# A change to a kernel

A Trainium2 kernel in raw Bass. Each change is traced through the code before it is run; then its result is given, and at the end why.

## The inputs

From the reference program:

~~~python
kernel_name = 'mk_hybrid_d1_jaxref_r8_3c020f'
~~~

The reference program's inputs, by name, type and shape:

~~~text
L0_attn_a_hidden_states: float32 [4, 512, 128]
L0_attn_a_rms1_w: float32 [128]
L0_attn_a_rms2_w: float32 [128]
L0_attn_a_in_proj_w: float32 [128, 512]
L0_attn_a_conv_w: float32 [256, 1, 4]
L0_attn_a_conv_b: float32 [256]
L0_attn_a_x_proj_w: float32 [256, 96]
L0_attn_a_dt_proj_w: float32 [64, 256]
L0_attn_a_dt_proj_b: float32 [256]
L0_attn_a_A_log: float32 [256, 16]
L0_attn_a_D_skip: float32 [256]
L0_attn_a_out_proj_w: float32 [256, 128]
L0_attn_a_router_w: float32 [128, 8]
L0_attn_a_Wg: float32 [8, 128, 512]
L0_attn_a_Wu: float32 [8, 128, 512]
L0_attn_a_Wd: float32 [8, 512, 128]
L0_attn_b_W_dq: float32 [64, 128]
L0_attn_b_W_uq: float32 [128, 64]
L0_attn_b_W_dkv: float32 [64, 128]
L0_attn_b_W_uk: float32 [128, 64]
L0_attn_b_W_uv: float32 [128, 64]
L0_attn_b_W_o: float32 [128, 128]
L0_ffn_w_gate: int32 [384, 128]
L0_ffn_w_up: int32 [384, 128]
L0_ffn_w_down: int32 [128, 384]
~~~

## The kernel

This version passes the check below. Parts that the changes do not touch are left out, as marked.

~~~python
from contextlib import ExitStack
import concourse.bass as bass
from concourse import mybir
F32 = mybir.dt.float32
BF16 = mybir.dt.bfloat16
F32R = mybir.dt.float32r
I32 = mybir.dt.int32
U32 = mybir.dt.uint32
ALU = mybir.AluOpType
ACT = mybir.ActivationFunctionType
AX = mybir.AxisListType.X
P = 128
EPS = 1e-5
NEG = -1.0e38
class Chain:
    def __init__(self, eng, sem):
        self.eng, self.sem, self.n = eng, sem, 0
    def link(self, ins):
        self.n += 1
        ins.then_inc(self.sem, 1)
        self.eng.wait_ge(self.sem, self.n)
def build(nc, x_in, rms1_w, rms2_w, in_proj_w, conv_w, conv_b, x_proj_w, dt_proj_w, dt_proj_b,
          A_log, D_skip, out_proj_w, router_w, Wg, Wu, Wd, W_dq, W_uq, W_dkv, W_uk, W_uv, W_o,
          w_gate, w_up, w_down, out):
    NB, L, D = x_in.shape
    NT = NB * L // P
    TB = L // P
    DI = in_proj_w.shape[1] // 2
    CT = DI // P
    NS = A_log.shape[1]
    DC = conv_w.shape[2]
    RK = dt_proj_w.shape[0]
    NE, _, FF = Wg.shape
    FT = FF // P
    HID = w_gate.shape[0]
    HT = HID // P
    QL, KVL = W_dq.shape[0], W_dkv.shape[0]
    NH, HS = 16, D // 16
    HG = 4
    HB = 2
    HL = HB * L
    QS = float(HS) ** -0.5
    DQ = 1.0 / 127.0
# ... lines 44 to 47 left out
    with ctx:
        def sb(name, shape, dt=F32):
            return ctx.enter_context(nc.sbuf_tensor(name, shape, dt))
        def sem(name):
            return ctx.enter_context(nc.semaphore(name))
        ps = ctx.enter_context(nc.psum_tensor("ps", [P, 8, 512], F32))
        def bank(k, n=1):
            return ps[:, k, :] if n == 1 else ps[:, k:k + n, :]
        x = sb("x", [P, NT, D])
        r = sb("r", [P, NT, D])
        nb = sb("nb", [P, 2, TB, D])
        xT = sb("xT", [P, 2, L])
        stats = sb("stats", [P, NT, 6])
        mv = sb("mv", [P, NT, 2])
        small = sb("small", [P, 4, NT])
        ident = sb("ident", [P, P])
        cmask = sb("cmask", [P, L])
        identb = sb("identb", [P, P], BF16)
        kmask = sb("kmask", [P, P], BF16)
        neghalf = sb("neghalf", [P, NT])
        moew = sb("moew", [P, 2, 3, FF])
        wgT = sb("wgT", [P, HID])
        wuT = sb("wuT", [P, HID])
        wdT = sb("wdT", [P, HT, D])
        mT = sb("mT", [P, D])
        vx = sb("vx", [P, D])
        w1c = sb("w1c", [P, 1])
        w2c = sb("w2c", [P, 1])
        rw = sb("rw", [P, NE])
        wtok = sb("wtok", [P, NT, NE])
        iota8 = sb("iota8", [P, NE])
        wqq = sb("wqq", [P, D])
        m8 = sb("m8", [P, NT])
        ARENA = 32 * 1024
        arena = sb("arena", [P, ARENA])
        at = [0]
        LATE = 4 * CT * HL
        with nc.sbuf_tensor("late", [P, LATE], F32) as late:
            pass
        w_hi = sb("w_hi", [P, 2, 2, FF], F32R)
        w_lo = sb("w_lo", [P, 2, 2, FF], F32R)
        x_hi = sb("x_hi", [P, NB, L], F32R)
        x_lo = sb("x_lo", [P, NB, L], F32R)
        def late_carve(first, shape):
            n = 1
            for d in shape:
                n *= d
            names = " ".join(f"a{i}" for i in range(len(shape)))
            return late[:, first:first + n].rearrange(f"p ({names}) -> p {names}",
                                                      **{f"a{i}": d for i, d in enumerate(shape)})
        def carve(shape, dt=F32):
            n = 1
            for s in shape:
                n *= s
            words = n if dt != BF16 else n // 2
            a = arena[:, at[0]:at[0] + words]
            at[0] += words
            assert at[0] <= ARENA, at[0]
            if dt != F32:
                a = a.bitcast(dt)
            names = " ".join(f"a{i}" for i in range(len(shape)))
            if len(shape) == 1:
                return a
            return a.rearrange(f"p ({names}) -> p {names}", **{f"a{i}": s for i, s in enumerate(shape)})
# ... lines 112 to 124 left out
        h2T = carve([NB, L])
# ... lines 126 to 159 left out
        QR = 7 * HS
        MR = QR + 3
        SL = 3
# ... lines 163 to 172 left out
        assert at[0] >= moe_from
        qp = carve([2, 3, L], BF16)
        mrow = carve([2, L], BF16)
        junk = late_carve(14 * L, [2, L])
        assert 16 * L <= LATE
        rs = carve([TB, NH])
        yn = carve([TB, D])
        fsg = carve([2, L])
        xA = carve([L])
        xE = carve([L])
        at[0] = max(at[0], moe_to)
        kz = carve([SL, 2, NH // 2, L], BF16)
        vv = carve([NB, TB, NH, 32])
        fhh = moew
        s_x = [sem(f"x_loaded{b}") for b in range(NB)]
        s_w = sem("mamba_weights_loaded")
        s_aw = sem("attn_ffn_weights_loaded")
        s_out = sem("out_stored")
        s_dch = sem("dve_chain")
        s_ach = sem("act_chain")
        s_pch = sem("pool_chain")
        s_const = sem("constants_ready")
        s_dconst = sem("dve_constants_ready")
        s_wflt = sem("ffn_weights_float")
# ... lines 197 to 245 left out
        s_wh = sem("expert_rounded")
        s_ws = sem("expert_split")
        s_hs = sem("moe_input_split")
        s_hm = sem("hidden_ready")
        s_dn = sem("down_done")
        s_acc = sem("expert_added")
        s_fn = sem("ffn_normalised")
        s_ft = sem("ffn_transposed")
        s_fxT = sem("ffn_xT_ready")
        s_fg = sem("ffn_gate_done")
        s_fu = sem("ffn_up_done")
        s_fs = sem("ffn_silu_done")
        s_fh = sem("ffn_hidden_ready")
        s_fd = sem("ffn_down_done")
        s_fa = sem("ffn_added")
        s_an = sem("attn_normalised")
        s_at = sem("attn_transposed")
        s_axT = sem("attn_xT_ready")
        s_aq = sem("attn_qk_done")
# ... lines 265 to 268 left out
        s_qk = [[sem(f"{w}_rows_placed{b}") for w in "qk"] for b in range(NB)]
# ... lines 270 to 280 left out
        s_ot = sem("o_copied")
        s_ott = sem("o_transposed")
        s_yn = sem("attn_divided")
        s_ya = sem("attn_added")
        block = ctx.enter_context(nc.Block())
        def wait(eng, s, n):
            if not isinstance(n, int) or n > 0:
                eng.wait_ge(s, n)
        def tiles(b):
            return slice(TB * b, TB * b + TB)
        max_rows = bank(7).bitcast(BF16)[0:6 * (NH // 4), 0:L]
        def ffn_input(p, b):
            return (xT[:, 0, :], xT[:, 1, :], xE[:, 0:L], xT[:, 0, :])[b] if p else h2T[:, b, :]
        def o_bank(b, qt):
            return 6 if b == NB - 1 and qt % 2 else 7
        def tiles_of(h):
            return slice(2 * TB * h, 2 * TB * h + 2 * TB)
        def mamba_in(h, c):
            return h2T[:, HB + c, :] if h else xT[:, c, :]
        loads = [(w1c[:, :], rms1_w.rearrange("(p o) -> p o", o=1)),
                 (w2c[:, :], rms2_w.rearrange("(p o) -> p o", o=1)),
                 (ipw[:, :], in_proj_w), (dtw[0:RK, :], dt_proj_w), (rw[:, :], router_w),
# ... lines 303 to 308 left out
        def turn(rows, cols=P):
            turn.n += 1
            return ps[0:rows, (turn.n - 1) % 4, 0:cols]
# ... lines 312 to 323 left out
                 (turn(KVL), auk[:, 0:KVL], aqqT[:, :], False, akT[0:KVL, :], n0 + 4),
                 (turn(KVL), auv[:, 0:KVL], aoT[:, :], False, av[0:KVL, :], n0 + 2),
                 (turn(P), adkv[0:KVL, :], akT[0:KVL, :], False, mT[:], n0 + 5),
                 (turn(P), adkv[0:KVL, :], av[0:KVL, :], False, vx[:], n0 + 6)]
        NPREP = len(prep)
        turns = (((0, 0, 0), (0, 2, P)), ((1, 0, 0), (1, 2, P)), ((0, 1, 0), (1, 1, 2 * P)), ((0, 3, 0),), ((1, 3, 0),))
        TURNS = len(turns)
        PAIRS, UNITS, LAG = NH // 2, (NH // 4) * TB, 2
        HP = PAIRS // 2
        uses = {"qk": "qk_rest", "o_turn": "o_add"}
        PATTERN = (("maxima", 0, "use", "maxima", 1, "maxima", "values", "short"),
                   (0, "use", "maxima", 1, "maxima", "values", "short"))
        steps, later, use = [], [], []
        for a in range(NB * PAIRS + HP + LAG):
            b, j = divmod(a, PAIRS)
            for n in range(1, NB):
                if a == max(0, PAIRS * n - 10):
                    later += [("norm", n), None, ("normalise", n), ("turn", n), ("qk", n, 0), ("qk", n, 1), ("vals", n)]
            turn_n = 0
# ... lines 343 to 368 left out
                            if short[0] in uses:
                                use = [(uses[short[0]],) + short[1:]]
            if b < NB and j % HP == HP - 1:
                steps.append(("split_max", b, j // HP))
                later = [None, ("place_max", b, j // HP)] + later
        steps.append(("values", NB * UNITS - 1))
        steps += use
        last = NB - 1
        in_moe = {(NB + 1, 2): [("f_norm", 0, 0)], (NB + 1, 3): [("f_normalise", 0, 0)], (NB + 2, 1): [("f_turn", 0, 0)],
                  (NB + 2, 2): [("f_norm", 0, 1)], (NB + 2, 3): [("f_normalise", 0, 1)], (NB + 3, 1): [("f_turn", 0, 1)],
                  (NB + 3, 2): [("f_norm", 0, 2)], (NB + 3, 3): [("f_normalise", 0, 2)]}
        before = [[("f_turn", 0, 2), ("f_norm", 0, 3)], [("o_turn", last, 0), ("o_turn", last, 1)] + later]
        in_ffn = [{(0, 0): [("f_normalise", 0, 3)], (0, 2): [("f_turn", 0, 3)], (1, 1): [("norm", 0)],
                   (1, 2): [("normalise", 0)], (2, 0): [("turn", 0)], (2, 1): [("qk", 0, 0), ("qk_rest", 0, 0)],
                   (2, 2): [("qk", 0, 1), ("qk_rest", 0, 1)], (3, 0): [("vals", 0)]},
                  {(0, 0): [("o_add", last, 0), ("o_turn", last, 2), ("o_add", last, 1)],
                   (0, 1): [("o_turn", last, 3), ("o_add", last, 2)], (0, 2): [("o_add", last, 3), ("f_norm", 1, 3)],
                   (1, 0): [("f_normalise", 1, 3)], (1, 1): [("f_turn", 1, 3)]}]
        whole = [event for events in in_moe.values() for event in events]
        for p in range(2):
            whole += before[p] + [event for events in in_ffn[p].values() for event in events] + (steps if p == 0 else [])
        def attend(parts, events):
            for name, *args in events:
                if name in parts:
                    parts[name](*args)
        @block.sync
        def _(sp):
# ... lines 396 to 429 left out
            def place_zeros(b):
                for r in range(2):
                    sp.dma_start(qq[64 * r + QR:64 * r + 64, b % SL, :, :],
                                 zeror[0:64 - QR, :].unsqueeze(1).to_broadcast([64 - QR, PAIRS, L])
                                 ).then_inc(s_qz[b], 16)
            def place(b, w, parts):
                g = b % SL
                for n, part in enumerate(((0, 0, 1, 0, 2, 1, 1), (0, 1, 0, 2, 0, 1, 2))[w]):
                    if part in parts:
                        for r in range(2):
                            rows = slice(64 * r + HS * n, 64 * r + HS * n + HS)
                            sp.dma_start(kz[rows, g, r, :, :] if w else qq[rows, g, :, :],
                                         qp[64 * r:64 * r + 64, w, part, :]).then_inc(s_qk[b][w], 16)
            def place_first(b, w):
                if b >= SL:
                    sp.wait_ge(s_s2, 2 * UNITS * (b - SL + 1))
                if w == 0 and b:
                    place_zeros(b)
                sp.wait_ge(s_qh, 2 * b + w + 1)
                place(b, w, (0,))
            def place_rest(b, w):
                sp.wait_ge(s_qp, 2 * (2 * b + w) + 2)
                place(b, w, (1, 2))
# ... lines 453 to 459 left out
        def _(pool):
            G = nc.gpsimd
# ... lines 462 to 480 left out
            def powers(col, width):
                asked[0] += 1
                pool.wait_ge(s_var, asked[0])
                G.tensor_tensor(small[:, 2, col:col + width], small[:, 1, col:col + width],
                                neghalf[:, col:col + width], ALU.pow).then_inc(s_rstd, 1)
# ... lines 486 to 513 left out
            def norm(b):
                powers(TB * b, TB)
            def add_output(b, qt):
                pool.wait_ge(s_yn, b * TB + qt + 1)
                G.tensor_tensor(x[:, TB * b + qt, :], x[:, TB * b + qt, :], yn[:, qt, :], ALU.add).then_inc(s_ya, 1)
            def split_qk(b, w):
                n = 2 * b + w
                pool.wait_ge(s_qr, n + 1)
                if b:
                    pool.wait_ge(s_qk[b - 1][w], 16 * 14)
                G.tensor_copy(qp[:, w, 1, :], qr[:, w, :]).then_inc(s_qp, 1)
                pool.wait_ge(s_qp, 2 * n + 1)
                G.tensor_tensor(qp[:, w, 2, :], qr[:, w, :], qp[:, w, 1, :], ALU.subtract).then_inc(s_qp, 1)
            def split_max(b, q):
                k, n = b % 2, 2 * b + q
                pool.wait_ge(s_mx, (2 * b + q + 1) * HP * TURNS)
                wait(pool, s_mt, n - 3)
                js = slice(HP * q, HP * q + HP)
                src, rest = nm[:, k, :, :, js], nr[:, k, :, :, js]
                first, second, third = (m3[:, k, q, :, :, c, :] for c in range(3))
                ch.link(G.tensor_copy(first, src))
                ch.link(G.tensor_tensor(rest, src, first, ALU.subtract))
                ch.link(G.tensor_copy(second, rest))
                G.tensor_tensor(third, rest, second, ALU.subtract).then_inc(s_m3, 1)
# ... lines 538 to 540 left out
        def _(act):
            S = nc.scalar
# ... lines 543 to 548 left out
            def mamba_input(h, c, k):
                act.wait_ge(s_tr, HB * h + c + 1)
                S.activation(mamba_in(h, c), bank(k), ACT.Copy, scale=w1c[:, 0:1]).then_inc(s_xT, 1)
            for c in range(HB):
                mamba_input(0, c, c)
            def moe_input(h):
                for c in range(HB):
                    b = HB * h + c
                    act.wait_ge(s_tr2, b + 1)
                    S.activation(h2T[:, b, :], bank(4 + c), ACT.Copy, scale=w2c[:, 0:1]).then_inc(s_h2T, 1)
            def logits(h):
                act.wait_ge(s_rt, h + 1)
                S.copy(wtok[:, tiles_of(h), :],
                       ps[:, 7 * h, 0:2 * TB * NE].rearrange("p (t e) -> p t e", e=NE)).then_inc(s_rx, 1)
            for h in range(HB):
                if h:
                    act.wait_ge(s_op, HB * h)
                for c in range(HB):
                    b = HB * h + c
                    banks = ((2, 3, 4, 5), (6, 7, 0, 1))[c]
                    for e in range(CT):
                        act.wait_ge(s_ip, 4 * b + e + 1)
                        S.copy(xip[:, c, e, 4:4 + L], bank(banks[e])).then_inc(s_xi, 1)
                    for e in range(CT):
                        act.wait_ge(s_ip, 4 * b + 2 + e + 1)
                        S.activation(zs[:, e, c * L:c * L + L], bank(banks[2 + e]), ACT.Silu).then_inc(s_zs, 1)
                for c in range(HB):
                    b = HB * h + c
                    for e, (done, src) in enumerate(((s_cv, bank((2, 6)[c])), (s_cd, v[:, c, 1, :]))):
                        act.wait_ge(done, b + 1)
                        S.activation(xc[:, e, c * L:c * L + L], src, ACT.Silu,
                                     bias=convb[:, e:e + 1]).then_inc(s_xc, 1)
# ... lines 581 to 588 left out
                for c in range(HB):
                    b = HB * h + c
                    act.wait_ge(s_pj, b + 1)
                    S.copy(dts[0:RK, c, :], ps[0:RK, (4, 0)[c], :]).then_inc(s_dts, 1)
                S.preload_act_table_set("natural_log_exp_and_others")
                for c in range(HB):
# ... lines 595 to 598 left out
                with act.Fori(0, NS // 2) as pair:
                    n0 = pair * 2
                    for k in range(2):
                        n = n0 + (h * NS + k)
                        act.wait_ge(s_bps, n + 1)
                        act.wait_ge(s_dbx, 2 * n + 2)
                        S.copy(bs[:, k, :].rearrange("p (c l) -> p c l", c=HB), bank(6, 2)).then_inc(s_bs, 1)
                        for e in range(CT):
                            act.wait_ge(s_scan, 2 * n + e + 1)
# ... lines 608 to 612 left out
            for n, (src, _, _, _, dst, _) in enumerate(prep):
                act.wait_ge(s_wp, n + 1)
                if n in (NPREP - 2, NPREP - 6):
                    S.activation(dst.rearrange("p (r d j) -> p j r d", r=2, d=HS),
                                 src.rearrange("p (j r d) -> p j r d", r=2, d=HS), ACT.Copy,
                                 scale=QS if n == NPREP - 2 else 1.0).then_inc(s_wpc, 1)
                else:
                    S.copy(dst, src).then_inc(s_wpc, 1)
            moe_input(HB - 1)
            logits(HB - 1)
# ... lines 623 to 625 left out
            def turn(b):
                act.wait_ge(s_at, b + 1)
                wait(act, s_av, b)
                S.copy(xA[:, 0:L], bank(7)).then_inc(s_axT, 1)
            def first_part(b, w):
                act.wait_ge(s_aq, 2 * b + w + 1)
                if b:
                    act.wait_ge(s_qk[b - 1][w], 16 * 14)
                S.copy(qp[:, w, 0, :], bank(7)).then_inc(s_qh, 1)
            def vals(b):
                act.wait_ge(s_av, b + 1)
                act.wait_ge(s_pad, 3)
                S.copy(vv[:, b, :, :, 0:HS], bank(7).rearrange("p (t h d) -> p t h d", t=TB, d=HS)).then_inc(s_vv, 1)
            def place_max(b, q):
                n = 2 * b + q
                act.wait_ge(s_mt, n + 1)
                if b:
                    act.wait_ge(s_mp[b - 1][q], 32)
                S.copy(mrow[0:6 * HP, q, :], max_rows).then_inc(s_mr, 1)
                act.wait_ge(s_mr, n + 1)
                for r in range(2):
                    act.dma_start(qq[64 * r + QR:64 * r + MR, b % SL, HP * q:HP * q + HP, :],
                                  mrow[3 * HP * r:3 * HP * (r + 1), q, :]).then_inc(s_mp[b][q], 16)
            def exps(c, q):
                kt = c % TB
                if q == 0:
                    wait(act, s_pv, c - 1)
                act.wait_ge(s_s2, 2 * c + q + 1)
                S.activation(pt[:, c % 2, 2 * q:2 * q + 2, kt * P:L], ps[:, 2 * q:2 * q + 2, kt * P:L],
                             ACT.Exp).then_inc(s_ex, 1)
            def outputs(c):
                if c % TB == TB - 1:
                    b, n = c // UNITS, c // TB
                    act.wait_ge(s_pv, c + 1)
                    wait(act, s_ott, b * TB)
                    S.copy(ot[:, n % 4, :], bank(6)).then_inc(s_ot, 1)
            def f_turn(p, b):
                act.wait_ge(s_ft, p * NB + b + 1)
                S.copy(ffn_input(p, b), bank(6 + p)).then_inc(s_fxT, 1)
            parts = dict(f_turn=f_turn, turn=turn, qk=first_part, vals=vals, place_max=place_max, scores=exps, values=outputs)
            def experts(e0, more):
                for j in range(2 * NB):
                    for f in range(FT):
                        m = e0 * (NB * FT) + (j * FT + f)
                        act.wait_ge(s_g, m + 1)
                        act.wait_ge(s_hm, m + 1)
                        S.activation(sg[:, f % 2, :], bank(f % 2), ACT.Silu).then_inc(s_sg, 1)
                        if not more and (j, f) in in_moe:
                            attend(parts, in_moe[j, f])
# ... lines 675 to 677 left out
            def ffn(p):
                attend(parts, before[p])
                for b in range(NB):
                    for f in range(HT):
                        m = (p * NB + b) * HT + f
                        act.wait_ge(s_fg, m + 1)
                        wait(act, s_fh, m - 1)
                        S.activation(fsg[:, m % 2, :], bank(m % 2), ACT.Silu, scale=DQ).then_inc(s_fs, 1)
                        attend(parts, in_ffn[p].get((b, f), []))
# ... lines 687 to 692 left out
        def _(dve):
            V = nc.vector
            ch = Chain(dve, s_dch)
            count = {"var": 0}
            def moments(src, b, n=TB):
                t0 = TB * b
                for j in range(n):
                    last = V.bn_stats(stats[:, t0 + j, :], src[:, t0 + j, :])
                ch.link(last)
                for j in range(n):
                    last = V.bn_aggr(mv[:, t0 + j, :], stats[:, t0 + j, :])
                ch.link(last)
            def power(n):
                count["var"] += 1
                n.then_inc(s_var, 1)
                dve.wait_ge(s_rstd, count["var"])
            def normalise(dst, src, t, rcol):
                return V.tensor_scalar(dst, src, mv[:, t, 0:1], rcol, ALU.subtract, ALU.mult)
            for c in range(HB):
# ... lines 712 to 749 left out
            def split_input(b):
                dve.wait_ge(s_h2T, b + 1)
                ch.link(V.tensor_copy(x_hi[:, b, :], h2T[:, b, :]))
                V.tensor_tensor(x_lo[:, b, :], h2T[:, b, :], x_hi[:, b, :].bitcast(F32),
                                ALU.subtract).then_inc(s_hs, 1)
            def split_expert(e, k):
                dve.wait_ge(s_mw[k], (e - k) * 24 + 48)
                w, hi, lo = (a[:, k, 0:2, :].rearrange("p w f -> p (w f)") for a in (moew, w_hi, w_lo))
                V.tensor_copy(hi, w).then_inc(s_wh, 1)
                dve.wait_ge(s_wh, e + 1)
                V.tensor_tensor(lo, w, hi.bitcast(F32), ALU.subtract).then_inc(s_ws, 1)
            input_norm(1)
            for h in range(HB):
                for c in range(HB):
# ... lines 764 to 767 left out
                    for k in range(1, DC):
                        dve.wait_ge(s_cc, (DC - 1) * b + k)
                        V.scalar_tensor_tensor(acc, xip[:, c, 1, 1 + k:1 + k + L], convw[:, 1, k:k + 1], acc,
                                               ALU.mult, ALU.add).then_inc(s_cd if k == DC - 1 else s_cc, 1)
                for c in range(HB):
                    b = HB * h + c
# ... lines 774 to 845 left out
            V.tensor_tensor(wtok[:, :, :], wtok[:, :, :], m8[:, :].unsqueeze(2).to_broadcast([P, NT, NE]),
                            ALU.subtract).then_inc(s_rs2, 1)
            split_input(2)
            dve.wait_ge(s_re, 1)
# ... lines 850 to 867 left out
            def experts(e0, more):
                def hidden(j, f):
                    m = e0 * (NB * FT) + (j * FT + f)
                    dve.wait_ge(s_sg, m + 1)
                    dve.wait_ge(s_u2, m + 1)
                    if f == 0:
                        dve.wait_ge(s_dn, e0 * NB + j + 7)
                    V.tensor_tensor(hh[:, j % 2, f, :], sg[:, f % 2, :], bank(2 + f % 2), ALU.mult).then_inc(s_hm, 1)
                def add(j):
                    b = j % NB
                    dve.wait_ge(s_dn, e0 * NB + j + 9)
                    for t in range(TB):
                        last = V.scalar_tensor_tensor(r[:, TB * b + t, :], ps[:, 4 + j % 2, t * P:t * P + P],
                                                      wtok[:, TB * b + t, bass.ds(e0 + j // NB, 1)],
                                                      r[:, TB * b + t, :], ALU.mult, ALU.add)
                    last.then_inc(s_acc, 1)
                for j in range(2 * NB):
                    for f in range(FT):
                        hidden(j, f)
                        if f == 1 and j:
                            add(j - 1)
                        if not more and (j, f) in in_moe:
                            attend(parts, in_moe[j, f])
                    if j % NB == 1:
                        if j < NB:
                            split_expert(e0 + 1, 1)
                        elif more:
                            split_expert(e0 + 2, 0)
                add(2 * NB - 1)
            ln_n = [0]
            def layernorm_start(b):
                sl = slice(TB * b, TB * b + TB)
                moments(x, b)
                count["var"] += 1
                V.tensor_scalar(small[:, 1, sl], mv[:, sl, 1], EPS, None, ALU.add).then_inc(s_var, 1)
            def layernorm_end(b, k, done):
                dve.wait_ge(s_rstd, count["var"])
                for j in range(TB):
                    t = TB * b + j
                    last = normalise(nb[:, k, j, :], x[:, t, :], t, small[:, 2, t:t + 1])
                last.then_inc(done, 1)
            turned = [(s_tr2, NB)]
            def norm(b):
                dve.wait_ge(s_fa, b + 1)
                layernorm_start(b)
            def f_norm(p, b):
                if p == 0:
                    dve.wait_ge(s_acc, 2 + (NE - 1) * NB + b + 1)
                    ch.link(V.tensor_tensor(x[:, tiles(b), :], x[:, tiles(b), :], r[:, tiles(b), :], ALU.add))
                else:
                    dve.wait_ge(s_ya, TB * (b + 1))
                layernorm_start(b)
            def normalise_block(b):
                dve.wait_ge(*turned[0])
                layernorm_end(b, b % 2, s_an)
                turned[0] = (s_at, b + 1)
            def f_normalise(p, b):
                dve.wait_ge(*turned[0])
                layernorm_end(b, b % 2, s_fn)
                turned[0] = (s_ft, p * NB + b + 1)
            def rest_part(b, w):
                dve.wait_ge(s_qh, 2 * b + w + 1)
                wait(dve, s_qp, 2 * (2 * b + w - 2) + 2)
                V.tensor_tensor(qr[:, w, :], bank(7), qp[:, w, 0, :], ALU.subtract).then_inc(s_qr, 1)
            def maxima(b, j, n):
                m = (b * PAIRS + j) * TURNS + n
                dve.wait_ge(s_s1, m + 1)
                if b >= 2 and j == n == 0:
                    dve.wait_ge(s_m3, 2 * b - 2)
                wait(dve, s_mx, m - 1)
                for r, qt, col in turns[n]:
                    w = (qt + 1) * P
# ... lines 940 to 943 left out
                last.then_inc(s_mx, 1)
            def finish(b, qt):
                n = b * TB + qt + 1
                dve.wait_ge(s_ott, n)
                o = bank(o_bank(b, qt)).rearrange("p (h w) -> p h w", w=32)
                V.reciprocal(rs[:, qt, :], o[:, :, HS]).then_inc(s_rs, 1)
                dve.wait_ge(s_rs, n)
                wait(dve, s_ya, n - TB)
                V.tensor_tensor(yn[:, qt, :].rearrange("p (h d) -> p h d", d=HS), o[:, :, 0:HS],
                                rs[:, qt, :].unsqueeze(2).to_broadcast([P, NH, HS]), ALU.mult).then_inc(s_yn, 1)
            parts = dict(norm=norm, normalise=normalise_block, f_norm=f_norm, f_normalise=f_normalise, qk_rest=rest_part, maxima=maxima, o_add=finish)
            with dve.Fori(0, NE // 2 - 1) as pair:
                experts(pair * 2, True)
            experts(NE - 2, False)
            def ffn(p):
                def hid(b, f):
                    m = (p * NB + b) * HT + f
                    dve.wait_ge(s_fs, m + 1)
                    dve.wait_ge(s_fu, m + 1)
                    if f == 0:
                        wait(dve, s_fd, p * NB + b - 1)
                    V.tensor_tensor(fhh[:, b % 2, f, :], fsg[:, m % 2, :], bank(2 + m % 2), ALU.mult).then_inc(s_fh, 1)
                def add(b):
                    q = p * NB + b
                    dve.wait_ge(s_fd, q + 1)
                    V.scalar_tensor_tensor(x[:, tiles(b), :], bank(4 + b % 2).rearrange("p (j d) -> p j d", j=TB),
                                           DQ * DQ, x[:, tiles(b), :], ALU.mult, ALU.add).then_inc(s_fa, 1)
# ... lines 971 to 983 left out
        def _(pe):
            T = nc.tensor
            def mm(o, l, rr, start=True, stop=True):
                return T.matmul(o, l, rr, start=start, stop=stop)
            pe.wait_ge(s_const, 2)
            def turn_input(h, c, k):
                pe.wait_ge(s_nb, HB * h + c + 1)
                for j in range(TB):
                    last = T.transpose(ps[:, k, j * P:j * P + P], nb[:, c, j, :], ident[:])
                last.then_inc(s_tr, 1)
            for c in range(HB):
                turn_input(0, c, c)
            def prepare():
                pe.wait_ge(s_wflt, 1)
                pe.wait_ge(s_aw, 16 * 9)
                for n, (o, l, rr, turned, _, need) in enumerate(prep):
                    wait(pe, s_wpc, max(need, n - 3))
                    (T.transpose(o, l, rr) if turned else mm(o, l, rr)).then_inc(s_wp, 1)
                pe.wait_ge(s_wpc, NPREP)
            def turn_h2(h):
                for c in range(HB):
                    b = HB * h + c
                    pe.wait_ge(s_h2, b + 1)
                    for j in range(TB):
                        last = T.transpose(ps[:, 4 + c, j * P:j * P + P], nb[:, c, j, :], ident[:])
                    last.then_inc(s_tr2, 1)
            def router(h):
                pe.wait_ge(s_h2T, HB * h + HB)
                for c in range(HB):
                    for j in range(TB):
                        t = c * TB + j
                        last = mm(ps[:, 7 * h, t * NE:t * NE + NE], h2T[:, HB * h + c, j * P:j * P + P], rw[:])
                last.then_inc(s_rt, 1)
            pe.wait_ge(s_w, 16 * len(loads))
            pe.wait_ge(s_dconst, 1)
            for h in range(HB):
# ... lines 1020 to 1022 left out
                for c in range(HB):
                    banks = ((2, 3, 4, 5), (6, 7, 0, 1))[c]
                    for m in range(4):
                        mm(bank(banks[m]), ipw[:, m * P:m * P + P], mamba_in(h, c)).then_inc(s_ip, 1)
                for c in range(HB):
                    b = HB * h + c
# ... lines 1029 to 1055 left out
                for c in range(HB):
                    b = HB * h + c
                    pe.wait_ge(s_dts, b + 1)
                    for e in range(CT):
                        mm(bank((2, 6)[c] + e), dtw[0:RK, e * P:e * P + P], dts[0:RK, c, :]).then_inc(s_dtp, 1)
                pe.wait_ge(s_v, HB * h + HB)
                pe.wait_ge(s_bc3, HB * h + HB)
                def ysum(k, e, stop):
                    for c in range(HB):
                        last = mm(bank(2 * e + c), ident[:], hC[:, k, e, c * L:c * L + L], start=False, stop=stop)
                    last.then_inc(s_ys, 1)
                def row(n):
                    return sel[0:96, bass.ds(n, 1), :].rearrange("p o q -> p (o q)")
                def spread_b(n):
                    pe.wait_ge(s_bs, n + h * NS)
                    for c in range(HB):
                        last = mm(bank(6 + c), row(n), bc3[0:96, c * L:c * L + L])
                    last.then_inc(s_bps, 1)
                def state(n, k):
                    gn = n + h * NS
                    pe.wait_ge(s_hc, 2 * gn + 2)
                    for c in range(HB):
                        last = mm(bank(4 + c), row(n + NS), bc3[0:96, c * L:c * L + L])
                    last.then_inc(s_cps, 1)
                    for e in range(CT):
                        ysum(1 - k, e, False)
# ... lines 1082 to 1112 left out
            def experts(e0, more):
                def gate_up(j, f):
                    k, b = j // NB, j % NB
                    m = e0 * (NB * FT) + (j * FT + f)
                    fs = slice(f * P, f * P + P)
                    if k == f == 0:
                        pe.wait_ge(s_hs, b + 1)
                    pe.wait_ge(s_hm, m + 1)
                    for i, done in enumerate((s_g, s_u2)):
                        o = bank(2 * i + f % 2)
                        mm(o, w_hi[:, k, i, fs], x_hi[:, b, :], True, False)
                        mm(o, w_hi[:, k, i, fs], x_lo[:, b, :], False, False)
                        mm(o, w_lo[:, k, i, fs], x_hi[:, b, :], False, True).then_inc(done, 1)
                def down(j):
                    k = j // NB
                    pe.wait_ge(s_hm, e0 * (NB * FT) + (j * FT + FT + 2))
                    pe.wait_ge(s_acc, e0 * NB + j + 1)
                    for t in range(TB):
                        for f in range(FT):
                            last = mm(ps[:, 4 + j % 2, t * P:t * P + P], hh[:, j % 2, f, t * P:t * P + P],
                                      moew[:, k, 2, f * P:f * P + P], start=(f == 0), stop=(f == FT - 1))
                    last.then_inc(s_dn, 1)
                for j in range(2 * NB):
                    if j % NB == 0:
                        pe.wait_ge(s_ws, e0 + (j // NB + 1))
                    for f in range(FT):
                        gate_up(j, f)
                        if f == 0 and j:
                            down(j - 1)
                        if not more and (j, f) in in_moe:
                            attend(parts, in_moe[j, f])
                down(2 * NB - 1)
            bank7_read = [[]]
            def bank7(reader, count):
                for s, n in bank7_read[0]:
                    pe.wait_ge(s, n)
                bank7_read[0] = list(zip(reader, count))
            def turn(b):
                pe.wait_ge(s_an, b + 1)
                bank7((s_axT,), (b + 1,))
                for j in range(TB):
                    last = T.transpose(ps[:, 7, j * P:j * P + P], nb[:, b % 2, j, :], ident[:])
                last.then_inc(s_at, 1)
            def qk(b, w):
                bank7((s_qh, s_qr), (2 * b + w + 1,) * 2)
                pe.wait_ge(s_axT, b + 1)
                mm(bank(7), (wqq, mT)[w][:], xA[:, 0:L]).then_inc(s_aq, 1)
            def vals(b):
                bank7((s_vv,), (b + 1,))
                for j in range(TB):
                    last = mm(ps[:, 7, j * P:j * P + P], xA[:, j * P:j * P + P], vx[:])
                last.then_inc(s_av, 1)
            def maxima(b, j, n):
                if j == n == 0:
                    for w in range(2):
                        pe.wait_ge(s_qk[b][w], 16 * 14)
                    pe.wait_ge(s_qz[b], 32)
                m = (b * PAIRS + j) * TURNS + n
                wait(pe, s_mx, m - 1)
                for r, qt, col in turns[n]:
                    w = (qt + 1) * P
                    last = mm(ps[:, 4 + m % 2, col:col + w], qq[:, b % SL, j, qt * P:qt * P + P],
                              kz[:, b % SL, r, j, 0:w])
                last.then_inc(s_s1, 1)
            def place_max(b, q):
                n = 2 * b + q
                pe.wait_ge(s_m3, n + 1)
                bank7((s_mr,), (n + 1,))
                for qt in range(TB):
                    last = T.transpose(max_rows[:, qt * P:qt * P + P],
                                       m3[:, b % 2, q, qt, :, :, :].rearrange("p r c j -> p (r c j)"), identb[:])
                last.then_inc(s_mt, 1)
            def scores(c, q):
                b, u, kt = c // UNITS, c // TB % 4, c % TB
                if c % (UNITS // 2) == 0 and q == 0:
                    pe.wait_ge(s_mp[b][u // 2], 32)
                wait(pe, s_ex, 2 * (c - 1) + q + 1)
                for r in range(2):
                    mm(ps[:, 2 * q + r, kt * P:L], kz[:, b % SL, r, 2 * u + q, kt * P:kt * P + P],
                       qq[:, b % SL, 2 * u + q, kt * P:L], stop=False)
                for r in range(2):
                    last = mm(ps[:, 2 * q + r, kt * P:kt * P + P], identb[:], kmask[:], start=False)
                last.then_inc(s_s2, 1)
            def values(c):
                b, u, kt = c // UNITS, c // TB % 4, c % TB
                pe.wait_ge(s_ex, 2 * c + 2)
                if kt == 0:
                    wait(pe, s_ot, c // TB)
                for g in range(4):
                    last = mm(ps[32 * g:32 * g + 32, 6, kt * P:L], vv[:, b, kt, 4 * u + g, :],
                              pt[:, c % 2, g, kt * P:L], start=(kt == 0), stop=(kt == TB - 1))
                last.then_inc(s_pv, 1)
            def finish(b, qt):
                pe.wait_ge(s_ot, 4 * (b + 1))
                if o_bank(b, qt) == 7:
                    bank7((s_yn,), (b * TB + qt + 1,))
                elif qt > 1:
                    pe.wait_ge(s_yn, b * TB + qt - 1)
                for u in range(4):
                    last = T.transpose(ps[:, o_bank(b, qt), u * P:u * P + P], ot[:, u, qt * P:qt * P + P], ident[:])
                last.then_inc(s_ott, 1)
            def f_turn(p, b):
                pe.wait_ge(s_fn, p * NB + b + 1)
                if p:
                    bank7((s_fxT,), (p * NB + b + 1,))
                else:
                    wait(pe, s_fxT, b)
                for j in range(TB):
                    last = T.transpose(ps[:, 6 + p, j * P:j * P + P], nb[:, b % 2, j, :], ident[:])
                last.then_inc(s_ft, 1)
            parts = dict(f_turn=f_turn, turn=turn, qk=qk, vals=vals, maxima=maxima, place_max=place_max, scores=scores,
                         values=values, o_turn=finish)
            with pe.Fori(0, NE // 2 - 1) as pair:
                experts(pair * 2, True)
            experts(NE - 2, False)
            pe.wait_ge(s_hm, 2 + NE * NB * FT)
            def ffn(p):
                def gate_up(b, f):
                    m = (p * NB + b) * HT + f
                    wait(pe, s_fh, m - 1)
                    mm(bank(m % 2), wgT[:, f * P:f * P + P], ffn_input(p, b)).then_inc(s_fg, 1)
                    mm(bank(2 + m % 2), wuT[:, f * P:f * P + P], ffn_input(p, b)).then_inc(s_fu, 1)
                def down(b):
                    q = p * NB + b
                    pe.wait_ge(s_fh, q * HT + HT)
                    if q == 0:
                        pe.wait_ge(s_acc, 2 + NE * NB)
                    wait(pe, s_fa, q - 1)
                    for t in range(TB):
                        for f in range(HT):
                            last = mm(ps[:, 4 + b % 2, t * P:t * P + P], fhh[:, b % 2, f, t * P:t * P + P],
                                      wdT[:, f, :], start=(f == 0), stop=(f == HT - 1))
                    last.then_inc(s_fd, 1)
                attend(parts, before[p])
                for b in range(NB):
                    pe.wait_ge(s_fxT, p * NB + b + 1)
                    for f in range(HT):
                        gate_up(b, f)
                        if f == 0 and b:
                            down(b - 1)
                        attend(parts, in_ffn[p].get((b, f), []))
                down(NB - 1)
            ffn(0)
            pe.wait_ge(s_fa, NB)
            pe.wait_ge(s_pad, 3)
# ... lines 1258 to 1260 left out
_INS = ["hidden_states", "rms1_w", "rms2_w", "in_proj_w", "conv_w", "conv_b", "x_proj_w", "dt_proj_w",
        "dt_proj_b", "A_log", "D_skip", "out_proj_w", "router_w", "Wg", "Wu", "Wd"]
_INS = ["L0_attn_a_" + n for n in _INS] + ["L0_attn_b_" + n for n in
                                           ("W_dq", "W_uq", "W_dkv", "W_uk", "W_uv", "W_o")]
_INS += ["L0_ffn_" + n for n in ("w_gate", "w_up", "w_down")]
_SHAPE = (4, 512, 128)
def kernel(**inputs):
# ... lines 1268 to 1273 left out
    for name in _INS:
        a = _np.ascontiguousarray(inputs[name])
        arrays[f"in_{name}"] = a
        args.append(nc.dram_tensor(f"in_{name}", a.shape, _mybir.dt.from_np(a.dtype), kind="ExternalInput").ap())
    out = nc.dram_tensor("out_0", _SHAPE, _mybir.dt.float32, kind="ExternalOutput").ap()
# ... lines 1279 to 1282 left out
~~~

## The check

Each version is built for the chip and then run in the instruction-level simulator with its race detector on. The run must end, and the outputs must be finite and agree with the reference within bounds. A version can fail by a data race, a semaphore race, a deadlock, NaN or inf, wrong values, a read of memory that it has not written, or a refusal by the build. The simulator fills memory that was never written with NaN and refuses most reads of bytes that still belong to an earlier tile. The race detector takes semaphore waits and drains, with what follows from them, as order. Queue order serves between TensorE's matmuls and transposes, except in the row-tile case below; on another engine it does not order a compute instruction's write after an earlier compute instruction's read, whatever the distance. It also counts as data races, when nothing orders them, two engines on one PSUM bank and 32-partition quadrant, reads included; two matmuls from different row tiles of one tiling mode into one bank and quadrant; and two Pool instructions in which different Q7 cores both read or both write the same 16 partitions, the cores being counted from each operand's start partition. A wait on an engine's compute instruction covers its earlier compute instructions. Most reads of SBUF or PSUM bytes last written under another tensor's name are refused, padding included.

## Change 1, to the kernel above

~~~diff
--- before.py
+++ after.py
@@ -66,8 +66,8 @@
         kmask = sb("kmask", [P, P], BF16)
         neghalf = sb("neghalf", [P, NT])
         moew = sb("moew", [P, 2, 3, FF])
-        wgT = sb("wgT", [P, HID])
-        wuT = sb("wuT", [P, HID])
+        wgT = sb("wgT", [P, HID], F32R)
+        wuT = sb("wuT", [P, HID], F32R)
         wdT = sb("wdT", [P, HT, D])
         mT = sb("mT", [P, D])
         vx = sb("vx", [P, D])
@@ -179,7 +179,6 @@
         yn = carve([TB, D])
         fsg = carve([2, L])
         xA = carve([L])
-        xE = carve([L])
         at[0] = max(at[0], moe_to)
         kz = carve([SL, 2, NH // 2, L], BF16)
         vv = carve([NB, TB, NH, 32])
@@ -252,6 +251,7 @@
         s_fn = sem("ffn_normalised")
         s_ft = sem("ffn_transposed")
         s_fxT = sem("ffn_xT_ready")
+        s_fxl = sem("ffn_xT_split")
         s_fg = sem("ffn_gate_done")
         s_fu = sem("ffn_up_done")
         s_fs = sem("ffn_silu_done")
@@ -289,8 +289,6 @@
         def tiles(b):
             return slice(TB * b, TB * b + TB)
         max_rows = bank(7).bitcast(BF16)[0:6 * (NH // 4), 0:L]
-        def ffn_input(p, b):
-            return (xT[:, 0, :], xT[:, 1, :], xE[:, 0:L], xT[:, 0, :])[b] if p else h2T[:, b, :]
         def o_bank(b, qt):
             return 6 if b == NB - 1 and qt % 2 else 7
         def tiles_of(h):
@@ -330,7 +328,7 @@
         TURNS = len(turns)
         PAIRS, UNITS, LAG = NH // 2, (NH // 4) * TB, 2
         HP = PAIRS // 2
-        uses = {"qk": "qk_rest", "o_turn": "o_add"}
+        uses = {"qk": "qk_rest", "o_turn": "o_add", "f_turn": "f_low"}
         PATTERN = (("maxima", 0, "use", "maxima", 1, "maxima", "values", "short"),
                    (0, "use", "maxima", 1, "maxima", "values", "short"))
         steps, later, use = [], [], []
@@ -375,15 +373,19 @@
         steps += use
         last = NB - 1
         in_moe = {(NB + 1, 2): [("f_norm", 0, 0)], (NB + 1, 3): [("f_normalise", 0, 0)], (NB + 2, 1): [("f_turn", 0, 0)],
-                  (NB + 2, 2): [("f_norm", 0, 1)], (NB + 2, 3): [("f_normalise", 0, 1)], (NB + 3, 1): [("f_turn", 0, 1)],
-                  (NB + 3, 2): [("f_norm", 0, 2)], (NB + 3, 3): [("f_normalise", 0, 2)]}
-        before = [[("f_turn", 0, 2), ("f_norm", 0, 3)], [("o_turn", last, 0), ("o_turn", last, 1)] + later]
-        in_ffn = [{(0, 0): [("f_normalise", 0, 3)], (0, 2): [("f_turn", 0, 3)], (1, 1): [("norm", 0)],
+                  (NB + 2, 2): [("f_low", 0, 0), ("f_norm", 0, 1)], (NB + 2, 3): [("f_normalise", 0, 1)], (NB + 3, 1): [("f_turn", 0, 1)],
+                  (NB + 3, 2): [("f_low", 0, 1), ("f_norm", 0, 2)], (NB + 3, 3): [("f_normalise", 0, 2)]}
+        left = [part for short in later if short
+                for part in ([short, ("f_low",) + short[1:]] if short[0] == "f_turn" else [short])]
+        before = [[("f_turn", 0, 2), ("f_norm", 0, 3), ("f_low", 0, 2)],
+                  [("o_turn", last, 0), ("o_turn", last, 1)] + left]
+        in_ffn = [{(0, 0): [("f_normalise", 0, 3)], (0, 2): [("f_turn", 0, 3)], (1, 0): [("f_low", 0, 3)],
+                   (1, 1): [("norm", 0)],
                    (1, 2): [("normalise", 0)], (2, 0): [("turn", 0)], (2, 1): [("qk", 0, 0), ("qk_rest", 0, 0)],
                    (2, 2): [("qk", 0, 1), ("qk_rest", 0, 1)], (3, 0): [("vals", 0)]},
                   {(0, 0): [("o_add", last, 0), ("o_turn", last, 2), ("o_add", last, 1)],
                    (0, 1): [("o_turn", last, 3), ("o_add", last, 2)], (0, 2): [("o_add", last, 3), ("f_norm", 1, 3)],
-                   (1, 0): [("f_normalise", 1, 3)], (1, 1): [("f_turn", 1, 3)]}]
+                   (1, 0): [("f_normalise", 1, 3)], (1, 1): [("f_turn", 1, 3)], (1, 2): [("f_low", 1, 3)]}]
         whole = [event for events in in_moe.values() for event in events]
         for p in range(2):
             whole += before[p] + [event for events in in_ffn[p].values() for event in events] + (steps if p == 0 else [])
@@ -661,7 +663,7 @@
                     S.copy(ot[:, n % 4, :], bank(6)).then_inc(s_ot, 1)
             def f_turn(p, b):
                 act.wait_ge(s_ft, p * NB + b + 1)
-                S.copy(ffn_input(p, b), bank(6 + p)).then_inc(s_fxT, 1)
+                S.copy(x_hi[:, b, :], bank(6 + p)).then_inc(s_fxT, 1)
             parts = dict(f_turn=f_turn, turn=turn, qk=first_part, vals=vals, place_max=place_max, scores=exps, values=outputs)
             def experts(e0, more):
                 for j in range(2 * NB):
@@ -925,6 +927,10 @@
                 dve.wait_ge(*turned[0])
                 layernorm_end(b, b % 2, s_fn)
                 turned[0] = (s_ft, p * NB + b + 1)
+            def f_low(p, b):
+                dve.wait_ge(s_fxT, p * NB + b + 1)
+                V.tensor_tensor(x_lo[:, b, :], bank(6 + p), x_hi[:, b, :].bitcast(F32),
+                                ALU.subtract).then_inc(s_fxl, 1)
             def rest_part(b, w):
                 dve.wait_ge(s_qh, 2 * b + w + 1)
                 wait(dve, s_qp, 2 * (2 * b + w - 2) + 2)
@@ -951,7 +957,7 @@
                 wait(dve, s_ya, n - TB)
                 V.tensor_tensor(yn[:, qt, :].rearrange("p (h d) -> p h d", d=HS), o[:, :, 0:HS],
                                 rs[:, qt, :].unsqueeze(2).to_broadcast([P, NH, HS]), ALU.mult).then_inc(s_yn, 1)
-            parts = dict(norm=norm, normalise=normalise_block, f_norm=f_norm, f_normalise=f_normalise, qk_rest=rest_part, maxima=maxima, o_add=finish)
+            parts = dict(norm=norm, normalise=normalise_block, f_norm=f_norm, f_normalise=f_normalise, f_low=f_low, qk_rest=rest_part, maxima=maxima, o_add=finish)
             with dve.Fori(0, NE // 2 - 1) as pair:
                 experts(pair * 2, True)
             experts(NE - 2, False)
@@ -1214,9 +1220,9 @@
             def f_turn(p, b):
                 pe.wait_ge(s_fn, p * NB + b + 1)
                 if p:
-                    bank7((s_fxT,), (p * NB + b + 1,))
+                    bank7((s_fxl,), (p * NB + b + 1,))
                 else:
-                    wait(pe, s_fxT, b)
+                    wait(pe, s_fxl, b)
                 for j in range(TB):
                     last = T.transpose(ps[:, 6 + p, j * P:j * P + P], nb[:, b % 2, j, :], ident[:])
                 last.then_inc(s_ft, 1)
@@ -1230,8 +1236,9 @@
                 def gate_up(b, f):
                     m = (p * NB + b) * HT + f
                     wait(pe, s_fh, m - 1)
-                    mm(bank(m % 2), wgT[:, f * P:f * P + P], ffn_input(p, b)).then_inc(s_fg, 1)
-                    mm(bank(2 + m % 2), wuT[:, f * P:f * P + P], ffn_input(p, b)).then_inc(s_fu, 1)
+                    for w, o, done in ((wgT, m % 2, s_fg), (wuT, 2 + m % 2, s_fu)):
+                        mm(bank(o), w[:, f * P:f * P + P], x_hi[:, b, :], True, False)
+                        mm(bank(o), w[:, f * P:f * P + P], x_lo[:, b, :], False, True).then_inc(done, 1)
                 def down(b):
                     q = p * NB + b
                     pe.wait_ge(s_fh, q * HT + HT)
@@ -1245,7 +1252,7 @@
                     last.then_inc(s_fd, 1)
                 attend(parts, before[p])
                 for b in range(NB):
-                    pe.wait_ge(s_fxT, p * NB + b + 1)
+                    pe.wait_ge(s_fxl, p * NB + b + 1)
                     for f in range(HT):
                         gate_up(b, f)
                         if f == 0 and b:
~~~

### Trace

1. The diff in order.
 - `wgT`, `wuT` become F32R, same shape [P, HID].
 - The arena tile `xE` goes, so `kz` and `vv` may start lower.
 - New semaphore `s_fxl`; `ffn_input` is removed.
 - `uses` gains f_turn → f_low; `left` replaces `later` in `before[1]`; f_low events enter `in_moe`, `before`, `in_ffn`.
 - ACT f_turn writes `x_hi[:, b, :]` instead of h2T/xT/xE.
 - DVE gains `f_low`: reads `bank(6 + p)` and `x_hi`, writes `x_lo`, increments `s_fxl`.
 - PE f_turn waits on `s_fxl`; gate_up issues two matmuls per output; the ffn loop waits on `s_fxl`.

2. Is `x_hi[:, 0, :]` still needed by the experts when ACT overwrites it? NB = 4, and the last `experts` call has j = 0..7 with b = j % 4. Its last read of x_hi/x_lo slot 0 is at j = 4. PE attends `("f_turn", 0, 0)` at (6, 1), after gate_up(6, 1). ACT waits `s_ft >= 1`, on the transpose behind those matmuls, and a wait on a PE instruction covers earlier ones. Slot 1 is last read at j = 5 and f_turn(0,1) sits at (7, 1). Slot 2 is last read at j = 6 and f_turn(0,2) is in `before[0]`. Slot 3 is last read at j = 7 and f_turn(0,3) comes at ffn (0, 2). DVE's own write of x_lo waits `s_fxT`, which follows `s_ft`, so it inherits the same order.

3. Who else touches slot b between phases? In phase 1, f_turn(1, b) follows all of PE's ffn(0), because the steps come after it in PE program order, and `s_ft >= 5 + b` covers those matmuls. DVE's read of x_hi in f_low(0, b) came before PE's `pe.wait_ge(s_fxl, p * NB + b + 1)`, so it is ordered before the new ACT write through PE.

4. Bank 6 in phase 0. The writers are PE transposes; the readers are ACT, then DVE after `dve.wait_ge(s_fxT, ...)`. The two reads cannot meet in time. The next transpose does `wait(pe, s_fxl, b)`: f_turn(0,1) needs 1, f_turn(0,2) needs 2, f_turn(0,3) needs 3. Experts use banks 0-5 and the FFN banks 0-5, so nothing else collides. The next user of bank 6 is `values(0)`, after PE has waited `s_fxl >= 4` for b = 3 of ffn(0).

5. Bank 7 in phase 1. `bank7((s_fxl,), (p * NB + b + 1,))` makes the next bank-7 writer wait for f_low. f_low itself waited for ACT's copy, so dropping `s_fxT` from the list loses nothing. f_turn(1,3) at (1,1) first waits for the reader of o_turn(last, 2), s_yn >= 15; DVE does that at (0, 1).

6. Does any DVE f_low wait on something behind it in DVE order? Phase 0:
 - (6,2) f_low(0,0): needs ACT f_turn at (6,1), which needs PE f_turn at (6,1), which needs s_fn 1 from DVE (5,3). Met.
 - (7,2) f_low(0,1): PE f_turn(0,1) at (7,1) needs s_fxl 1 (done at (6,2)) and s_fn 2 from (6,3). Met.
 - `before[0]` f_low(0,2): PE f_turn(0,2) needs s_fxl 2 and s_fn 3 from (7,3). PE's down(7) and its s_hm wait lie in front of it; DVE has issued all hidden products and `add(2 * NB - 1)` by then.
 - f_low(0,3) at ffn (1,0): PE turned it at (0,2), with s_fn 4 from DVE (0,0) and s_fxl 3 from `before[0]`. PE needs s_fxl 4 only at b = 3. No cycle.

7. Phase 1 in the steps. Each PATTERN has one "use" and one "short", and `if short[0] in uses: use = [...]` gives f_low(1, b) at the next use, ahead of the next short, as qk_rest is placed. The part that pops them is left out. A short that writes bank 7 waits s_fxl, whose f_low comes earlier in the DVE list. f_low waits PE f_turn and ACT's copy, which stand in an earlier step. `steps += use` catches the last one.

8. Could `left` hold an f_turn in `before[1]`? It would make DVE's f_low wait for PE's f_turn, which waits `s_yn >= 13` from o_turn(last, 0), whose o_add stands at ffn(1) (0, 0), behind f_low. That would be a cycle. In the earlier version such a PE f_turn would also block gate_up(0, 0). Its only release is DVE's o_add at (0, 0), and DVE's attend order against `hid` is left out. If `hid` comes first, as in `experts`, the earlier version would have hung, so `later` holds no f_turn. The f_turn(1,3) event is explicitly at (1,1), and f_norm(1,2) needs only s_ya 12, available during block 3, so f_turn(1,0..2) can all fit in the steps. The list itself is built in unprinted lines; no printed line puts an f_turn there, and the residue stays a risk.

9. ffn(1) end: f_normalise(1,3) at (1,0), f_turn at (1,1), f_low at (1,2), PE wait s_fxl 8 at b = 3. All three engines reach them before PE needs the value. PE's `down(0)` at (1,0) needs s_fh 4 from hid(0, 3), which stands before DVE's (1,2).

10. Accumulation in gate_up: start True/False then False/True on one bank, one group open there. `done` sits on the second matmul, so readers wait for both. The bank reuse wait `wait(pe, s_fh, m - 1)` stands before both outputs, and s_fh follows DVE's read and, through s_fs, ACT's. No other engine enters between.

11. Legality. Both operands of each new matmul are F32R, as in the expert matmuls; N = L = 512 fits one bank. f_low has one PSUM input and one SBUF input, both from partition 0, with fp32 data. ACT reads PSUM and writes SBUF as F32R; the later subtraction uses the stored bits, so hi + lo recovers the input whichever way the copy rounds. Is wgT legally written as F32R? Its writer is in unprinted lines. `s_wflt` ("ffn_weights_float") and the `prep` rows point to a conversion, a PE transpose and `S.copy(dst, src)`; a casting DMA from SP would be refused, but an integer weight would have needed a cast before too.

12. Values. Only x is split, while the weights have no low part. `scale=DQ` with DQ = 1/127 and `DQ * DQ` in add suggest weights held as integers of at most 127 in magnitude, with few significant bits, so rounding to F32R should leave them exact. Any error from x_lo's rounding is at most second order.

13. Space and names. xE appears only in the removed `ffn_input` among printed lines. `kz` still starts at `max(at[0], moe_to)`, so it stays off the MoE area; the arena total only shrinks. One more semaphore is small. xT is no longer written after Mamba, and no printed reader remains.

14. Weighing. No race or cycle appears in the printed lines. The riskiest new access is the overwrite of x_hi while experts still run, closed by `act.wait_ge(s_ft, p * NB + b + 1)` behind the transposes. The unprinted parts leave two smaller risks: an f_turn inside `left`, and the writer of wgT. The forecast is that the version should pass.

Verdict before the run: it passes the check (chance of passing: 79 in 100).

### Result

The version failed with a data race.

~~~text
RaceCondition: Single-core race (core 0)
WRITE(late) without proper synchronization with prior op READ(x_hi) which is DVE instruction #1373, but this WRITE is only synchronized with DVE instructions through #1372.
Prior Instruction I-3674 : DVE TensorTensor wait:S[ffn_xT_ready]>=7 out=[dt.float32r@x_lo_set+1024:[[2048, 128], [1, 512]]] in=[dt.float32@ps_set+3584:[[4096, 128], [1, 512]], dt.float32@x_hi_set+1024:[[2048, 128], [1, 512]]] op=AluOpType.subtract  update:S[ffn_xT_split]++1
Current Instruction I-1588 : ACT TensorCopy wait:S[o_transposed]>=12 out=[dt.float32@late_set+5120:[[8192, 128], [1, 512]]] in=[dt.float32@ps_set+3072:[[4096, 128], [1, 512]]]  update:S[o_copied]++1
~~~

## Trying a fix

The message says ACT's copy into `ot`, `late` element 5120, is not ordered after DVE's `f_low(1, 2)` reading `x_hi` element 1024. `late` is released before `w_hi`, `w_lo`, `x_hi` and `x_lo`, 2048 words each, are allocated, so `x_hi` likely starts at 4096 and slot 2 is word 5120. `S.copy(x_hi[:, b, :], ...)` set it off: phase 1 inputs are made while attention still writes `ot` and `junk`. A wait alone would still let `ot` destroy the input before ffn(1). A repair can supply storage attention leaves alone, for both halves and all blocks. `r` is last read, among printed lines, by `f_norm(0, b)` and holds four high blocks; the old `xT`, `xE`, `xT` rotation fits the low ones. Phase 0 finishes before those attention writes.

~~~diff
--- before.py
+++ after.py
@@ -180,4 +180,5 @@
         fsg = carve([2, L])
         xA = carve([L])
+        xE = carve([L])
         at[0] = max(at[0], moe_to)
         kz = carve([SL, 2, NH // 2, L], BF16)
@@ -289,4 +290,9 @@
         def tiles(b):
             return slice(TB * b, TB * b + TB)
+        def ffn_halves(p, b):
+            if not p:
+                return x_hi[:, b, :], x_lo[:, b, :]
+            low = (xT[:, 0, :], xT[:, 1, :], xE[:, 0:L], xT[:, 0, :])[b]
+            return r[:, tiles(b), :].rearrange("p j d -> p (j d)").bitcast(F32R), low.bitcast(F32R)
         max_rows = bank(7).bitcast(BF16)[0:6 * (NH // 4), 0:L]
         def o_bank(b, qt):
@@ -664,5 +670,5 @@
             def f_turn(p, b):
                 act.wait_ge(s_ft, p * NB + b + 1)
-                S.copy(x_hi[:, b, :], bank(6 + p)).then_inc(s_fxT, 1)
+                S.copy(ffn_halves(p, b)[0], bank(6 + p)).then_inc(s_fxT, 1)
             parts = dict(f_turn=f_turn, turn=turn, qk=first_part, vals=vals, place_max=place_max, scores=exps, values=outputs)
             def experts(e0, more):
@@ -930,6 +936,6 @@
             def f_low(p, b):
                 dve.wait_ge(s_fxT, p * NB + b + 1)
-                V.tensor_tensor(x_lo[:, b, :], bank(6 + p), x_hi[:, b, :].bitcast(F32),
-                                ALU.subtract).then_inc(s_fxl, 1)
+                hi, lo = ffn_halves(p, b)
+                V.tensor_tensor(lo, bank(6 + p), hi.bitcast(F32), ALU.subtract).then_inc(s_fxl, 1)
             def rest_part(b, w):
                 dve.wait_ge(s_qh, 2 * b + w + 1)
@@ -1237,7 +1243,8 @@
                     m = (p * NB + b) * HT + f
                     wait(pe, s_fh, m - 1)
+                    hi, lo = ffn_halves(p, b)
                     for w, o, done in ((wgT, m % 2, s_fg), (wuT, 2 + m % 2, s_fu)):
-                        mm(bank(o), w[:, f * P:f * P + P], x_hi[:, b, :], True, False)
-                        mm(bank(o), w[:, f * P:f * P + P], x_lo[:, b, :], False, True).then_inc(done, 1)
+                        mm(bank(o), w[:, f * P:f * P + P], hi, True, False)
+                        mm(bank(o), w[:, f * P:f * P + P], lo, False, True).then_inc(done, 1)
                 def down(b):
                     q = p * NB + b
~~~

Phase 1 now touches neither `x_hi` nor `x_lo`, so `ot` and `junk` cannot meet it. ACT's write of `r` follows `f_norm(0, b)` through `s_fn` and `s_ft`. The last low block reuses `xT[:, 0, :]` after block 0's matmuls, through `s_ft` and `s_fxT`. `xE` returns to its fitting place in the arena and no semaphore is added. The remaining risks are a left-out late reader of `r` and the F32R views; both look small. Chance of passing: 86 in 100.

The patched version was refused by the build.

~~~text
DOES NOT COMPILE: [INTERNAL_ERROR] [NCC_INLA001] Unhandled exception with message: === BIR verification failed ===
Reason: Instruction output is consumed by FP32r matmult I-6836 but is not rounded to FP32r
Instruction: I-1679
Opcode: TensorScalarPtr
Instruction Source: (TensorScalarPtr: I-1679)Source Kernel "kernel:"File "kernel.py",line 718
Output index: 0
Argument AP:
Access Pattern: [[2048,128],[1,128]]
Offset: 0
Memory Location: {r}@SB<0,24704>(128x8192)#Internal DebugInfo: <r||[128, 16, 128]>
[cut]
~~~

### A second try, on top of the first

The build never reached the simulator, so the first cause is untested; the patch fell short. FP32r matmul I-6836 reads the `bitcast(F32R)` view of `r`, while TensorScalarPtr I-1679, another writer of `r`, is not rounded to FP32r; the rest is cut. A view of a tensor that such an instruction writes as F32 cannot be the operand. `xT` and the arena's `xE` carry the same slip. A repair can supply tensors declared F32R that attention has finished with. `w_hi` and `w_lo` are idle after the experts; they cover `late` words 0 to 4095, likely `pt`, below the `ot` write at 5120. Phase 1 input therefore stays F32 in `xT` and `xE` during attention, and DVE splits it in ffn(1), after `s_pv` reaches `NB * UNITS`. Bank 7 again waits only for ACT's copy.

~~~diff
--- before.py
+++ after.py
@@ -293,6 +293,7 @@
             if not p:
                 return x_hi[:, b, :], x_lo[:, b, :]
-            low = (xT[:, 0, :], xT[:, 1, :], xE[:, 0:L], xT[:, 0, :])[b]
-            return r[:, tiles(b), :].rearrange("p j d -> p (j d)").bitcast(F32R), low.bitcast(F32R)
+            return w_hi[:, b // 2, b % 2, :], w_lo[:, b // 2, b % 2, :]
+        def ffn_input(b):
+            return (xT[:, 0, :], xT[:, 1, :], xE[:, 0:L], xT[:, 0, :])[b]
         max_rows = bank(7).bitcast(BF16)[0:6 * (NH // 4), 0:L]
         def o_bank(b, qt):
@@ -335,5 +336,5 @@
         PAIRS, UNITS, LAG = NH // 2, (NH // 4) * TB, 2
         HP = PAIRS // 2
-        uses = {"qk": "qk_rest", "o_turn": "o_add", "f_turn": "f_low"}
+        uses = {"qk": "qk_rest", "o_turn": "o_add"}
         PATTERN = (("maxima", 0, "use", "maxima", 1, "maxima", "values", "short"),
                    (0, "use", "maxima", 1, "maxima", "values", "short"))
@@ -382,8 +383,6 @@
                   (NB + 2, 2): [("f_low", 0, 0), ("f_norm", 0, 1)], (NB + 2, 3): [("f_normalise", 0, 1)], (NB + 3, 1): [("f_turn", 0, 1)],
                   (NB + 3, 2): [("f_low", 0, 1), ("f_norm", 0, 2)], (NB + 3, 3): [("f_normalise", 0, 2)]}
-        left = [part for short in later if short
-                for part in ([short, ("f_low",) + short[1:]] if short[0] == "f_turn" else [short])]
         before = [[("f_turn", 0, 2), ("f_norm", 0, 3), ("f_low", 0, 2)],
-                  [("o_turn", last, 0), ("o_turn", last, 1)] + left]
+                  [("o_turn", last, 0), ("o_turn", last, 1)] + later + [("f_low", 1, b) for b in range(NB - 1)]]
         in_ffn = [{(0, 0): [("f_normalise", 0, 3)], (0, 2): [("f_turn", 0, 3)], (1, 0): [("f_low", 0, 3)],
                    (1, 1): [("norm", 0)],
@@ -670,5 +669,5 @@
             def f_turn(p, b):
                 act.wait_ge(s_ft, p * NB + b + 1)
-                S.copy(ffn_halves(p, b)[0], bank(6 + p)).then_inc(s_fxT, 1)
+                S.copy(ffn_input(b) if p else x_hi[:, b, :], bank(6 + p)).then_inc(s_fxT, 1)
             parts = dict(f_turn=f_turn, turn=turn, qk=first_part, vals=vals, place_max=place_max, scores=exps, values=outputs)
             def experts(e0, more):
@@ -937,5 +936,9 @@
                 dve.wait_ge(s_fxT, p * NB + b + 1)
                 hi, lo = ffn_halves(p, b)
-                V.tensor_tensor(lo, bank(6 + p), hi.bitcast(F32), ALU.subtract).then_inc(s_fxl, 1)
+                src = ffn_input(b) if p else bank(6)
+                if p:
+                    dve.wait_ge(s_pv, NB * UNITS)
+                    ch.link(V.tensor_copy(hi, src))
+                V.tensor_tensor(lo, src, hi.bitcast(F32), ALU.subtract).then_inc(s_fxl, 1)
             def rest_part(b, w):
                 dve.wait_ge(s_qh, 2 * b + w + 1)
@@ -1227,5 +1230,5 @@
                 pe.wait_ge(s_fn, p * NB + b + 1)
                 if p:
-                    bank7((s_fxl,), (p * NB + b + 1,))
+                    bank7((s_fxT,), (p * NB + b + 1,))
                 else:
                     wait(pe, s_fxl, b)
~~~

Every FP32r operand is again a declared F32R tensor, written as F32R. The wait for 64 `s_pv` counts puts the splits after the last read of `pt`, and PE issues all of `values` before ffn(1), so no cycle forms. ACT's reuse of `xT[:, 0, :]` follows DVE's first split through `s_fn` and `s_ft`. The main risk is the left-out layout of `late`: `ot` must lie above word 4095. Left-out event placement is a smaller one. Chance of passing: 84 in 100.

The patched version passed the check.

The run confirms that phase 1 split into `w_hi` and `w_lo` passes the build and the simulator; the patched version was not run on a chip. The patch cures the fault. That `pt` is what lies under them stays a guess at left-out lines. It gives up splitting during attention and adds a DVE copy per block; `f_low(1, 1)` and `f_low(1, 2)` could stand later in ffn(1).

## Why change 1 failed

A tile laid over another's bytes is usable only where no live view of the other covers the same bytes. `late` is opened and closed at once, so the split tiles share its words, and attention still uses its views after the MoE. Before the change, `ffn_input` kept phase 1 in `xT` and `xE`, outside `late`.

A chip would be harmed too, as the buffer layout and the message's addresses show.

The first try met a second rule: the build wants what an FP32r matmul consumes to be rounded to FP32r where it is written. Both new writers in the first try, the copy into `r` and the subtraction, used the F32R view. The writer that the message names, TensorScalarPtr I-1679, is another write of `r`, and the call of `normalise` that makes it is not in the printed lines. An F32R view therefore did not free the tensor's other writers from the rule.

The trace in hindsight. Step 3 went wrong. It asked "Who else touches slot b between phases?" and followed only accesses under the names x_hi and x_lo. Step 2 had the same limit, and step 14 called the overwrite during the experts the riskiest access. Step 13 checked only the arena, never `late`.

Printed code gave the warning: `with nc.sbuf_tensor("late", [P, LATE], F32) as late:` with `pass` stands just before the four split tiles, and `junk = late_carve(14 * L, [2, L])` is carved among the attention tiles. Words 7168 to 8191 are `x_lo` slots 2 and 3 when FF is 512. Phase-1 turns are interleaved with attention, so asking whether any `late` view is live then would have exposed the hazard.

Step 9 also misstates a count: `down(0)` in ffn(1) has q = 4 and needs `s_fh` >= 5 * HT, not 4. Its `hid(0, 3)` does not exist either: `fhh` is `moew`, whose third axis has 3 entries, so f ends at 2. Both slips are harmless. The possible cycle in step 8 did not show in the patched version, which keeps `later` in `before[1]` and puts the three `f_low` events behind it.

To carry over. When a change keeps an existing SBUF tile live into a later phase, check every tensor laid over its bytes, especially one whose context was closed at once, and not only the accesses under the tile's own name.
